# A change to a kernel

A Trainium2 kernel in raw Bass. Each change is traced through the code before it is run; then its result is given, and at the end why.

## The inputs

The reference program's inputs, by name, type and shape:

~~~text
x: float32 [2, 1024, 256]
cond_2048: float32 [2, 512]
cond_1024: float32 [2, 256]
mask_BxS_ik0: int32 [2, 1024]
mask_BxS_ff1: float32 [2, 1024]
L0_cond_ln_g: float32 [256]
L0_cond_ln_b: float32 [256]
L0_cond_ada_w: float32 [768, 512]
L0_cond_ada_b: float32 [768]
L0_cond_in_proj_w: float32 [1024, 256]
L0_cond_conv_w: float32 [512, 4]
L0_cond_conv_b: float32 [512]
L0_cond_x_proj_w: float32 [96, 512]
L0_cond_dt_proj_w: float32 [512, 64]
L0_cond_dt_proj_b: float32 [512]
L0_cond_A_log: float32 [512, 16]
L0_cond_D_param: float32 [512]
L0_cond_out_proj_w: float32 [256, 512]
L1_cond_norm1_g: float32 [256]
L1_cond_norm1_b: float32 [256]
L1_cond_norm2_g: float32 [256]
L1_cond_norm2_b: float32 [256]
L1_cond_Wx: float32 [512, 256]
L1_cond_bx: float32 [512]
L1_cond_Wz: float32 [512, 256]
L1_cond_bz: float32 [512]
L1_cond_Wf: float32 [256, 512]
L1_cond_bf: float32 [256]
L1_cond_Wada: float32 [768, 512]
L1_cond_bada: float32 [768]
L1_cond_Wc1: float32 [512, 512]
L1_cond_bc1: float32 [512]
L1_cond_Wc2: float32 [512, 512]
L1_cond_bc2: float32 [512]
L1_cond_Wdbc1: float32 [96, 512]
L1_cond_Wdt1: float32 [512, 64]
L1_cond_bdt1: float32 [512]
L1_cond_Alog1: float32 [512, 16]
L1_cond_Dp1: float32 [512]
L1_cond_Wdbc2: float32 [96, 512]
L1_cond_Wdt2: float32 [512, 64]
L1_cond_bdt2: float32 [512]
L1_cond_Alog2: float32 [512, 16]
L1_cond_Dp2: float32 [512]
L2_cond_norm_scale: float32 [256]
L2_cond_norm_bias: float32 [256]
L2_cond_Wq: float32 [256, 256]
L2_cond_bq: float32 [256]
L2_cond_Wk: float32 [256, 256]
L2_cond_bk: float32 [256]
L2_cond_Wv: float32 [256, 256]
L2_cond_bv: float32 [256]
L2_cond_film_emb_W: float32 [512, 512]
L2_cond_film_emb_b: float32 [512]
L2_cond_film_norm_scale: float32 [256]
L2_cond_film_norm_bias: float32 [256]
L2_cond_film_out_W: float32 [256, 256]
L2_cond_film_out_b: float32 [256]
L3_cond_norm_w: float32 [256]
L3_cond_norm_b: float32 [256]
L3_cond_q_w: float32 [256, 256]
L3_cond_q_b: float32 [256]
L3_cond_k_w: float32 [256, 256]
L3_cond_k_b: float32 [256]
L3_cond_v_w: float32 [256, 256]
L3_cond_v_b: float32 [256]
L3_cond_emb_w: float32 [512, 512]
L3_cond_emb_b: float32 [512]
L3_cond_sb_norm_w: float32 [256]
L3_cond_sb_norm_b: float32 [256]
L3_cond_out_w: float32 [256, 256]
L3_cond_out_b: float32 [256]
~~~

## The kernel

This version passes the check below. Parts that the changes do not touch are left out, as marked.

~~~python
import concourse.bass as bass
import concourse.mybir as mybir
from concourse.alu_op_type import AluOpType as ALU
from collections import namedtuple
from contextlib import ExitStack
F32 = mybir.dt.float32
BF16 = mybir.dt.bfloat16
I32 = mybir.dt.int32
ACT = mybir.ActivationFunctionType
AX = mybir.AxisListType
P = 128
BATCH = 2
SEQ = 1024
D = 256
DI = 512
NS = 16
RANK = 64
CONV = 4
HEADS = 16
HD = D // HEADS
EPS = 1e-5
KD = D // P
KE = DI // P
TT = SEQ // P
TC = 512
CHUNKS = SEQ // TC
XP = RANK + 2 * NS
TB = TC // P
RING = 5
# ... lines 30 to 39 left out
ADA = [768, 768, 512, 512]
# ... lines 41 to 45 left out
W1_X, W1_Z = 0, KD * DI
W1_C = KD * DI + KE * D
# ... lines 48 to 56 left out
QUADS = HEADS // QH
# ... lines 58 to 63 left out
WORK = [Chunk(0, b, 0, c, False, c == 1) for b in range(BATCH) for c in range(CHUNKS)]
# ... lines 65 to 70 left out
NK = len(WORK)
HALVES = 2 * NS
TOTAL = NK * HALVES
FRESH = [k for k, c in enumerate(WORK) if c.layer == 0 or not c.backward]
GATED = [k for k, c in enumerate(WORK) if c.layer == 0 or c.backward]
FIRSTS = [k for k, c in enumerate(WORK) if not c.second]
TURNS = [k for k in range(NK) if k == 0 or WORK[k].which != WORK[k - 1].which]
NORM = {}
for _k in FRESH:
# ... lines 80 to 95 stand in the diff
GROUPS += turn_groups(0) + [("xi", 0, e) for e in range(KE)] + head_groups(0) + turn_groups(1)
for _j in range(NK + 1):
    _k = _j + 1
# ... lines 99 to 104 stand in the diff
        GROUPS += [("ada", 1, i) for i in range(len(ADA_PIECES[1]))]
    if _fold in (0, 1):
        GROUPS += [("fold", _fold, 0)]
    if _j - 1 in GATED:
        GROUPS += [("out", _j - 1, i) for i in range(2)]
    if _j == NK - 1:
        GROUPS += [(name, 0, i) for name in ("2xT", "2q", "2v", "2kT") for i in range(4)]
# ... lines 112 to 117 stand in the diff
    if _k + 1 < NK and WORK[_k + 1].layer == 0:
        GROUPS += turn_groups(_k + 1)
G = {key: n for n, key in enumerate(GROUPS)}
TAKER = ["dve" if key[0] == "out" else "scan" if key[0] == "ahead" else "act" for key in GROUPS]
SIDES = [slice(0, P // 2), slice(P // 2, P)]
QUARTERS = [(q, bank, SIDES[bank ^ q], SIDES[bank]) for q in range(2) for bank in range(2)]
AHEAD = {HALVES * (k - 1) + (SILU0 if c.layer == 0 else SILU1) + 1: k for k, c in enumerate(WORK) if k and k in GATED}
def taken(n):
    return TAKER[:n + 1].count(TAKER[n])
def done(*key):
    return sum(t != "scan" for t in TAKER[:G[key] + 1])
class Beside:
    def __init__(self, steps):
        self.steps, self.at = steps, next(steps, None)
# ... lines 132 to 143 left out
    return sum((k[0] in OUTS) == (key[0] in OUTS) for k in STAGES[:T[key] + 1])
def build(nc, x, cond_t, cols_in, rows_in, ada_w, ada_b, w0, w1, wdt, w23, mask2_row, mask2_col, mask3_row, mask3_col,
          out):
    ctx = ExitStack()
    with ctx:
        def sb(name, shape, dt=F32):
            return ctx.enter_context(nc.sbuf_tensor(name, shape, dt))
        def sem(name):
            return ctx.enter_context(nc.semaphore(name))
# ... lines 153 to 155 left out
        wl1 = sb("wl1", [P, max(NW1, 4 * TT * D)])
        wdts = sb("wdts", [P, 3, DI])
        wl23 = sb("wl23", [P, 2, NWA])
        rows = sb("rows", [P, NROWS])
        ada = sb("ada", [P, BATCH, D])
        cols = sb("cols", [P, NCOLS])
        hbuf = sb("hbuf", [P, RING, 2, TC])
        cbuf = sb("cbuf", [P, CRING, TC])
        hlast = sb("hlast", [P, KE, NS])
        bcs = sb("bcs", [3 * 2 * NS, SEQ], BF16)
        ident = sb("ident", [P, P])
# ... lines 167 to 189 left out
        m3c = sb("m3c", [P, BATCH * TT])
        small = sb("small", [P, 6 * KD])
# ... lines 192 to 197 stand in the diff
        scr_mask = nc.dram_tensor("scr_mask", [BATCH, 3, SEQ], BF16)
        scr_max = nc.dram_tensor("scr_max", [JOBS, 3, UNITS, P], BF16)
        A, B, C, E, F = range(5)
# ... lines 201 to 211 left out
        wl23_flat = wl23[:, :, :].rearrange("p a n -> p (a n)")
# ... lines 213 to 219 left out
        ws = [block_of(slots[:, E, n * half:(n + 1) * half]) for n in range(2)]
# ... lines 221 to 228 left out
        xp_out = wl23_flat[0:XP, 1536:2048]
# ... lines 230 to 233 left out
        b_raw = wl23_flat[RANK:RANK + NS, 1536:2048]
        b_parts = [wdts[RANK:RANK + NS, n, 0:TC // 2].bitcast(BF16) for n in range(3)]
# ... lines 236 to 249 left out
        wx1 = wl1[:, W1_X:W1_Z].rearrange("p (k m) -> p k m", k=KD)
        wz1 = wl1[:, W1_Z:W1_C].rearrange("p (k m) -> p k m", k=KE)
        wc1 = wl1[:, W1_C:W1_XP].rearrange("p (d k m) -> p d k m", d=2, k=KE)
# ... lines 253 to 258 stand in the diff
            return xt[:, at:at + TB, :]
        def coefficient(c, e, n):
            at = (C_A if c.which == 0 else C_A1 + (c.which - 1) * KE * NS) + e * NS + n
            return cols[:, at:at + 1]
# ... lines 263 to 269 stand in the diff
        ld_small, ld_masks, ld_w0, ld_w1, ld_w23 = (sem(n) for n in ("ld_small", "ld_masks", "ld_w0", "ld_w1", "ld_w23"))
        ld_bias, bias_ready = sem("ld_bias"), sem("bias_ready")
        ld_rows, ld_adarows, ld_adacols = sem("ld_rows"), sem("ld_adarows"), sem("ld_adacols")
        made, consts_ready = sem("made"), sem("consts_ready")
        t_done, t_act, t_dve = sem("t_done"), sem("t_act"), sem("t_dve")
        dve_step, act_step, pool_step = sem("dve_step"), sem("act_step"), sem("pool_step")
        sct_ready, ada_ready, ada_stored = sem("sct_ready"), sem("ada_ready"), sem("ada_stored")
        cols_ready, a_ready, x_cols_ready = sem("cols_ready"), sem("a_ready"), sem("x_cols_ready")
        var_ready, std_ready, xn_ready = sem("var_ready"), sem("std_ready"), sem("xn_ready")
        grouped, taken_act, taken_dve = sem("grouped"), sem("taken_act"), sem("taken_dve")
        stats_ready, inverse_ready, nmr_ready, normed = sem("stats_ready"), sem("inverse_ready"), sem("nmr_ready"), sem("normed")
        cond_rows_ready, x1_ready, skip_added = sem("cond_rows_ready"), sem("x1_ready"), sem("skip_added")
        halo_ready, conv_ready, u_ready, z_ready = sem("halo_ready"), sem("conv_ready"), sem("u_ready"), sem("z_ready")
        b_hi, b_rest, b_mid, b_low = sem("b_hi"), sem("b_rest"), sem("b_mid"), sem("b_low")
        b_placed, c_stored, ld_c = sem("b_placed"), sem("c_stored"), [sem(f"ld_c{n}") for n in range(CRING)]
# ... lines 285 to 290 stand in the diff
        stored = sem("stored")
        ld_mask2, q_shifted, q_exp, qn_ready = sem("ld_mask2"), sem("q_shifted"), sem("q_exp"), sem("qn_ready")
        k_masked, k_exp, kn_ready = sem("k_masked"), sem("k_exp"), sem("kn_ready")
        outer_ready, h_ready, never_ready = sem("outer_ready"), sem("h_ready"), sem("never_ready")
        ld_mask3, mask_split, mask_stored = sem("ld_mask3"), sem("mask_split"), sem("mask_stored")
        qk_mid, qk_split, parts_stored, ones_stored = sem("qk_mid"), sem("qk_split"), sem("parts_stored"), sem("ones_stored")
        ld_stack = [sem(f"ld_stack{n}") for n in range(QUADS)]
        ld_max = [sem(f"ld_max{n}") for n in range(QUADS)]
        scored, maxed = sem("scored"), sem("maxed")
        max_found, max_turned, max_read = sem("max_found"), sem("max_turned"), sem("max_read")
        max_split, max_stored = sem("max_split"), sem("max_stored")
        quads_clear, v_quad_ready = sem("quads_clear"), sem("v_quad_ready")
        shifted, exped, weighed_v = sem("shifted"), sem("exped"), sem("weighed_v")
        o_out, o_turned, inverted, normalized = sem("o_out"), sem("o_turned"), sem("inverted"), sem("normalized")
# ... lines 305 to 365 left out
        def sync_attention(sp, load_mask2):
# ... lines 367 to 378 left out
            def load_stack(job):
                b, quad = job // QUADS, job % QUADS
                for r, pair in enumerate(TERMS):
                    for side in range(2):
                        src = scr_qk[b, side, pair[side]].rearrange("(g h d) t -> g d h t", g=QUADS, d=HD)[quad]
# ... lines 384 to 716 left out
        def vector_attention(dve, link, close_scans, add_last_out):
# ... lines 718 to 765 left out
            def split(side, b):
                name, src, parts = (("3q", q3T[b], q_parts[b]), ("3k", k3T[b], k_parts[b]))[side]
# ... lines 768 to 888 left out
        def _(sp):
# ... lines 890 to 900 left out
            def load_conditioning_rows():
                for b in range(BATCH):
                    src = scr_ada[b:b + 1, ADA0[1]:ADA0[1] + ADA[1]]
                    sp.dma_start(ada1[:, b, :], src.to_broadcast([P, ADA[1]])).then_inc(ld_adarows, 16)
            def load_film_columns():
                for layer in range(2):
                    for b in range(BATCH):
                        src = scr_ada[b, ADA0[2 + layer]:ADA0[2 + layer] + 2 * D].rearrange("(k p) -> p k", p=P)
                        sp.dma_start(f_ada[:, layer, b, :], src, allow_slow_non_contiguous=True).then_inc(ld_fcols, 16)
            def load_mask2(b):
                sp.dma_start(L2[b].mask, mask2_row[b:b + 1, :].to_broadcast([P, SEQ])).then_inc(ld_mask2, 16)
            def load_c(at):
# ... lines 913 to 918 left out
                sp.dma_start(cbuf[:, at % CRING, :], scr_c[k, n:n + 1, :].to_broadcast([P, TC])).then_inc(ld_c[at % CRING], 16)
            def spread_inputs(k):
                sp.wait_ge(taken_act, taken(G["xp", k, 0]))
                sp.dma_start(scr_c[k], xp_out[RANK + NS:XP, :]).then_inc(c_stored, 16)
                sp.wait_ge(b_hi, k + 1)
# ... lines 924 to 933 stand in the diff
                    sp.wait_ge(grouped, done("ada", 1, 3))
                    sp.dma_start(wl1[:, 0:NW1], w1).then_inc(ld_w1, 16)
                    load_conditioning_rows()
                    load_film_columns()
# ... lines 938 to 943 stand in the diff
                    sp.wait_ge(out_weights_ready, 2 * BATCH)
                    sp.wait_ge(skip_added, 2 * BATCH)
                    sp.wait_ge(b_placed, 48 * NK)
                    sp.wait_ge(c_stored, 16 * NK)
                    sp.dma_start(wl23[:, 0, :], w23[:, 0, :]).then_inc(ld_w23, 16)
                    sp.wait_ge(summed, HALVES * (j - 1) + NS + 2)
                    load_mask2(0)
                    yield 22
                    sp.wait_ge(summed, HALVES * j + NS + 1)
# ... lines 953 to 957 left out
            for b in range(BATCH):
                at = RANK + b * NS
                sp.dma_start(hflat[at:at + NS, 0:SEQ], mask3_row[b:b + 1, :].to_broadcast([NS, SEQ])).then_inc(ld_mask3, 16)
            sp.dma_start(w0s[:, 0:NW0], w0).then_inc(ld_w0, 16)
            sp.dma_start(wdts[0:RANK, :, :], wdt).then_inc(ld_w0, 16)
            sp.dma_start(bias_raw, rows_in[:, NROWS:].to_broadcast([3, NBIAS * D])).then_inc(ld_bias, 16)
            sp.dma_start(rows[:, :], rows_in[:, 0:NROWS].to_broadcast([P, NROWS])).then_inc(ld_rows, 16)
# ... lines 965 to 994 left out
        def _(pool):
# ... lines 996 to 1000 left out
            def rows_of(v):
                return v.rearrange("p (o d) -> p o d", o=1).to_broadcast([P, TB, D])
            def out_weights(n, src, gate):
                pool.tensor_tensor(w_gated[:, :, :], src, gate.rearrange("p (o d) -> p o d", o=1).to_broadcast([P, KE, D]),
                                   ALU.mult).then_inc(out_weights_ready, 1)
            def convolve(k):
# ... lines 1007 to 1013 stand in the diff
                taps, ws_last = xi[:, EP, :], w[:, EP, :]
                at = C_CONVW + EP * CONV
                link(pool.tensor_scalar(ws_last, taps[:, 3:3 + TC], cols[:, at + 3:at + 4],
                                        cols[:, C_CONVB + EP:C_CONVB + EP + 1], ALU.mult, ALU.add))
                for tap in range(CONV - 2, -1, -1):
                    yield 0
                    link(pool.tensor_scalar(tap_product, taps[:, tap:tap + TC], cols[:, at + tap:at + tap + 1], None, ALU.mult))
# ... lines 1021 to 1032 left out
            def skip(k):
                yield 0
                pool.wait_ge(normed, NORM[k][1] + 1)
                link(pool.tensor_tensor(x1, x1, rows_of(rows[:, R_BF:R_BF + D]), ALU.add))
                yield 0
                link(pool.tensor_tensor(x1, x1, rows_of(ada1[:, WORK[k].b, 2 * D:3 * D]), ALU.mult))
                yield 0
                pool.tensor_tensor(own_rows(k), own_rows(k), x1, ALU.add).then_inc(skip_added, 1)
# ... lines 1041 to 1047 stand in the diff
                    pool.wait_ge(weighed, HALVES * (k - 1) + 25)
# ... lines 1049 to 1055 stand in the diff
                pool.wait_ge(log_ready, k * KE + e + 1)
                pool.tensor_tensor(dt[:, e, :], dt[:, e, :], w[:, e, :], ALU.add).then_inc(dt_ready, 1)
            def input_of(k, e):
                dt, w = dts[k % 2], ws[k % 2]
                pool.wait_ge(dt_ready, k * KE + e + 1)
                pool.tensor_tensor(w[:, e, :], dt[:, e, :], u_now[:, e, :], ALU.mult).then_inc(w_ready, 1)
# ... lines 1062 to 1066 left out
            def beside(j):
# ... lines 1068 to 1071 left out
                if j in (2, 5, 9):
                    b = WORK[j].b
                    yield {2: 17, 5: 8, 9: 8}[j]
                    pool.wait_ge(grouped, done("out", {2: 1, 5: 3, 9: 7}[j], 1))
# ... lines 1076 to 1090 left out
                if k:
                    pool.wait_ge(weighed, HALVES * (k - 1) + 24)
                yield from split_b(k)
                yield 27
                for e in range(2):
# ... lines 1096 to 1101 stand in the diff
            pool.memset(zeros[:, :], 0.0).then_inc(made, 1)
            pool.memset(eps[:, :], EPS).then_inc(made, 1)
            pool.memset(ones[:, :], 1.0).then_inc(made, 1)
            pool.wait_ge(made, 6)
            pool.affine_select(out=ident[:, :], in_=ident[:, :], compare_op=ALU.not_equal, fill=1.0, base=0,
# ... lines 1107 to 1125 left out
            for j in range(NK):
                c = WORK[j]
                side = Beside(beside(j))
                for h in range(HALVES):
# ... lines 1130 to 1135 left out
                    hs = hbuf[:, at % RING, :, :]
# ... lines 1137 to 1142 left out
        def _(pe):
            def begin(*key):
                n = G[key]
                if n >= 2 and TAKER[n - 2] == "scan":
                    _, k, q = GROUPS[n - 2]
                    pe.wait_ge(scanned, 2 * next(at for at in AHEAD if AHEAD[at] == k) + q + 1)
                elif n >= 2:
                    pe.wait_ge(taken_dve if TAKER[n - 2] == "dve" else taken_act, taken(n - 2))
                return group_bank(key)
# ... lines 1152 to 1179 left out
            def project_out(k, at):
                src = zs[k % 2]
# ... lines 1182 to 1193 left out
            def turn(k):
                c = WORK[k]
                src = xn1 if c.layer else xn0
# ... lines 1197 to 1202 left out
            def from_x(name, k, e, w, at):
                src = xT[WORK[k].at if WORK[k].layer else 0]
# ... lines 1205 to 1219 left out
            def low_rank(k):
# ... lines 1221 to 1226 left out
                for e in range(KE):
                    if e == 2 and c.layer:
                        yield 22
                    if c.layer:
                        pe.wait_ge(taken_act, taken(G["u", k, e]))
                    last = pe.matmul(ps[0:XP, :], w[:, e, :], u_now[:, e, :], start=e == 0, stop=e == KE - 1)
                last.then_inc(grouped, 1)
            def steps_of(k, e):
                if e == 0:
                    pe.wait_ge(taken_act, taken(G["xp", k, 0]))
                pe.matmul(begin("dt", k, e), wdts[0:RANK, WORK[k].which, e * P:(e + 1) * P], xp_out[0:RANK, :],
                          start=True, stop=True).then_inc(grouped, 1)
            def head(k):
                c = WORK[k]
                if c.layer == 0:
# ... lines 1242 to 1245 left out
                    for e in range(KE):
                        yield 16 + e
                        from_x("z", k, e, w_in, DI + e * P)
                else:
                    if c.backward:
# ... lines 1251 to 1256 stand in the diff
                yield from low_rank(k)
                for e in range(2):
                    yield 24 + e
                    steps_of(k, e)
            def beside(j):
                k, d = j + 1, j - FOLDS
                first = k < NK and WORK[k].layer == 0
                if 0 <= j < NK:
# ... lines 1265 to 1270 stand in the diff
                    for e in range(KE):
                        yield 2 + e
# ... lines 1273 to 1283 left out
                if j == NK - 1:
                    yield from attention_inputs()
                if d in (0, 1):
# ... lines 1287 to 1292 stand in the diff
                    yield from head(k)
                if k + 1 < NK and WORK[k + 1].layer == 0:
                    yield 27
                    turn(k + 1)
            def attention_inputs():
# ... lines 1298 to 1300 left out
                for i in range(4):
# ... lines 1302 to 1306 left out
                    last.then_inc(grouped, 1)
                yield 13
                pe.wait_ge(ld_w23, 16)
                pe.wait_ge(taken_act, taken(G["2xT", 0, 3]))
                pe.wait_ge(bias_ready, 1)
                for name, at, wn, bias in (("2q", 13, w[:, 0], BQ2), ("2v", 18, w[:, 2], BV2)):
                    for i in range(4):
                        ps = begin(name, 0, i)
                        pe.matmul(ps, ones[:, :], bias_of(bias), start=True, stop=False, skip_group_check=True)
                        for q in range(2):
# ... lines 1317 to 1320 left out
                            if q:
                                last.then_inc(grouped, 1)
                            yield at + (2 * i + q + 2) // 2
                for i in range(4):
                    mt, side = divmod(i, 2)
                    ps = begin("2kT", 0, i)
                    for k in range(KD):
                        last = pe.matmul(ps, w[:, 1, k, mt * P:(mt + 1) * P], m.xT[:, k, side * 512:side * 512 + 512],
                                         start=k == 0, stop=k == KD - 1)
                        if k == KD - 1:
                            last.then_inc(grouped, 1)
                        yield 24 + i
# ... lines 1333 to 1344 stand in the diff
                if n == 0:
                    pe.wait_ge(y_free, 2 * k + p)
                    if p == 0:
                        pe.wait_ge(diag_ready, sum(t <= k for t in TURNS))
                    for q, bank, side, rows_of in QUARTERS:
                        e = 2 * p + q
                        pe.matmul(psum[side, bank, :], diag_d[rows_of, e, rows_of], u_now[rows_of, e, :],
# ... lines 1352 to 1360 left out
                last.then_inc(summed, 1)
# ... lines 1362 to 1369 left out
            for at in range(2):
                spread(at)
            for j in range(NK):
# ... lines 1373 to 1382 stand in the diff
                add_state(at)
            for _ in beside(NK):
                pass
            pe.wait_ge(taken_dve, TAKER.count("dve"))
            tensor_attention(pe)
        @block.scalar
        def _(act):
# ... lines 1390 to 1394 left out
            def take(*key):
                act.wait_ge(grouped, done(*key))
                return group_bank(key)
            def conditioning_out(n):
                for i, (at, size) in enumerate(ADA_PIECES[n]):
                    yield (7, 8, 8, 9)[i]
                    act.activation(adas[n][:, at - ADA0[n]:at - ADA0[n] + size], take("ada", n, i)[0:BATCH, 0:size],
                                   ACT.Identity).then_inc(taken_act, 1)
# ... lines 1403 to 1414 left out
            def turned_out(k):
# ... lines 1416 to 1419 left out
                for m in range(KD):
# ... lines 1421 to 1424 left out
                    act.activation(dst[:, m, :], take("xT", k, m), ACT.Identity, scale=scale, bias=bias).then_inc(taken_act, 1)
            def halo(k):
                if k:
                    act.wait_ge(conv_ready, k)
                    act.wait_ge(taken_act, taken(G["cv", k - 1, EP - 1]))
                src = xi[:, :, TC:TC + 3] if WORK[k].at else zeros[:, :].rearrange("p (e t) -> p e t", e=KE)
                act.activation(xi[:, :, 0:3], src, ACT.Identity).then_inc(halo_ready, 1)
                act.wait_ge(halo_ready, k + 1)
            def rows_out(k):
                ps = take("xp", k, 0)
                if k:
# ... lines 1436 to 1443 stand in the diff
                if c.layer == 0:
# ... lines 1445 to 1451 stand in the diff
            def step_exp(k, e):
                w = ws[k % 2]
                act.wait_ge(taken_act, taken(G["dt", k, e]))
                act.activation(w[:, e, :], w[:, e, :], ACT.Exp, scale=-1.0).then_inc(exp_ready, 1)
            def step_log(k, e):
                w = ws[k % 2]
                act.wait_ge(exp_ready, k * KE + e + 1)
                act.activation(w[:, e, :], w[:, e, :], ACT.Ln, bias=1.0).then_inc(log_ready, 1)
            def silus(k):
                act.preload_act_table_set("silu_and_others")
                if k in GATED:
                    act.wait_ge(taken_act, taken(G["z", k, KE - 1]))
                    z = zs[k % 2].rearrange("p e t -> p (e t)")
                    act.activation(z, z, ACT.Silu).then_inc(z_ready, 1)
                if WORK[k].layer == 0:
                    act.wait_ge(taken_act, taken(G["cv", k, EP - 1]))
                    act.wait_ge(conv_ready, k + 1)
                    if k:
                        act.wait_ge(summed, HALVES * (k - 1) + NS + 1)
# ... lines 1471 to 1480 left out
            def folded_bias(d):
# ... lines 1482 to 1485 left out
                last.then_inc(taken_act, 1)
            def folded_weights(d):
                take("fold", d, KD)
                for m in range(KD):
                    act.activation(wg1[d][:, m, :], take("fold", d, 1 + m), ACT.Identity).then_inc(taken_act, 1)
            def input_out(k, e):
                act.activation(xi[:, e, 3:TC + 3], take("xi", k, e), ACT.Identity).then_inc(taken_act, 1)
            def z_out(k, at, step, **kw):
                for e in range(KE):
# ... lines 1495 to 1497 left out
                    act.activation(zs[k % 2][:, e, :], take("z", k, e), ACT.Identity, **kw).then_inc(taken_act, 1)
            def ahead(k):
# ... lines 1500 to 1502 left out
                            decays(at, q)
            def head(k):
# ... lines 1505 to 1511 stand in the diff
                        yield 12 + 2 * e
                        act.activation(ws[k % 2][:, e, :], take("cv", k, e), ACT.Identity,
                                       bias=cols[:, C_CONVB + e:C_CONVB + e + 1]).then_inc(taken_act, 1)
# ... lines 1515 to 1522 left out
                else:
                    for e in range(KE):
                        yield (19, 19, 21, 21)[e]
                        if e == 0:
                            act.wait_ge(summed, HALVES * (k - 1) + NS + 1)
                        at = C_BC + (c.which - 1) * KE + e
                        act.activation(u_now[:, e, :], take("u", k, e), ACT.Identity, bias=cols[:, at:at + 1]).then_inc(taken_act, 1)
                yield 23
                rows_out(k)
                if k in TURNS:
# ... lines 1533 to 1539 stand in the diff
                step_in(k, 1)
                yield 27
                step_log(k, 0)
# ... lines 1543 to 1549 left out
            def attention_inputs():
# ... lines 1551 to 1557 left out
                for i in range(4):
                    k, side = divmod(i, 2)
                    yield 10 + i
                    act.activation(m.xT[:, k, side * 512:side * 512 + 512], take("2xT", 0, i), ACT.Identity,
                                   scale=cols[:, C_N + k:C_N + k + 1], bias=cols[:, C_N + KD + k:C_N + KD + k + 1]).then_inc(taken_act, 1)
# ... lines 1563 to 1575 left out
            def beside(j):
# ... lines 1577 to 1586 left out
                else:
# ... lines 1588 to 1598 left out
                    if k in FRESH and not first:
                        if k == FRESH[BATCH * CHUNKS]:
                            act.wait_ge(conv_ready, BATCH * CHUNKS)
                        else:
                            act.wait_ge(skip_added, FRESH.index(k) - BATCH * CHUNKS)
                        invert(k, 0)
                    if k == NK:
                        invert_tokens()
                    yield 4
# ... lines 1608 to 1614 stand in the diff
                    yield 6
                    if first:
# ... lines 1617 to 1619 left out
                if k >= NK:
# ... lines 1621 to 1625 left out
                if k in FRESH and not first:
# ... lines 1627 to 1632 left out
                    yield 13
                    normalize(k, 1, xn1, x1, range(TB))
# ... lines 1635 to 1640 stand in the diff
                    yield from z_out(k, 5, 2)
# ... lines 1642 to 1647 stand in the diff
                        invert(1, 0)
                        normalize(1, 0, xn0, own_rows(1), range(TB))
                    yield 28
                    turned_out(k + 1)
            def decays(at, q):
                k, h = divmod(at, HALVES)
                p, n = divmod(h, NS)
                e = 2 * p + q
                if h % NS == 0:
# ... lines 1657 to 1662 stand in the diff
                act.activation(decay_bank(at, q), dts[k % 2][:, e, :], ACT.Exp, scale=coefficient(WORK[k], e, n)).then_inc(decay, 1)
            def save(at):
                k, h = divmod(at, HALVES)
                p, n = divmod(h, NS)
                end = 0 if WORK[k].backward else TC - 1
                act.wait_ge(scanned, 2 * at + 2)
                act.activation(hlast[:, 2 * p:2 * p + 2, n:n + 1], hbuf[:, at % RING, :, end:end + 1], ACT.Identity).then_inc(saved, 1)
            def keep_sums(k, p):
                act.wait_ge(summed, HALVES * k + (p + 1) * NS)
                act.activation(y_forward[WORK[k].at][:, 2 * p:2 * p + 2, :], psum[:, 0:2, :], ACT.Identity).then_inc(y_free, 1)
# ... lines 1673 to 1701 left out
        def _(dve):
# ... lines 1703 to 1773 left out
            def beside(j):
# ... lines 1775 to 1795 left out
                if j - 1 in GATED:
# ... lines 1797 to 1800 left out
                    for i in range(2):
                        yield start + 2 * i
                        dve.wait_ge(grouped, done("out", j - 1, i))
# ... lines 1804 to 1806 left out
                if fresh:
                    yield 10
                    dve.wait_ge(x1_ready, FRESH.index(k) - BATCH * CHUNKS + 1)
# ... lines 1810 to 1819 left out
            def load(at):
                k, h = divmod(at, HALVES)
# ... lines 1822 to 1828 stand in the diff
                                  psum[:, 2 + at % 2:3 + at % 2, :].to_broadcast([P, 2, TC]), ALU.mult).then_inc(dbu, 1)
            def scan(at):
                k, h = divmod(at, HALVES)
                c, (p, n) = WORK[k], divmod(h, NS)
# ... lines 1833 to 1844 stand in the diff
                dve.wait_ge(summed, HALVES * k + (p + 1) * NS)
                z = zs[k % 2][:, 2 * p:2 * p + 2, :]
                dve.tensor_tensor(z, psum[:, 0:2, :], z, ALU.mult).then_inc(y_free, 1)
# ... lines 1848 to 1871 left out
            load(0)
            for j in range(NK):
# ... lines 1874 to 1880 stand in the diff
                        gate(j - 1, 1)
                    if h == NS + 1 and j in GATED:
                        gate(j, 0)
                    side.up_to(h)
                side.up_to(2 * HALVES)
            def close_scans():
                gate(NK - 1, 1)
            def add_last_out():
                for _ in beside(NK):
                    pass
                dve.wait_ge(taken_dve, TAKER.count("dve"))
            vector_attention(dve, link, close_scans, add_last_out)
def pack(inputs):
# ... lines 1894 to 1926 left out
    rows = np.concatenate([g1("norm1_g"), g1("norm1_b"), g1("bf"), g2("bq"), g2("bv"), g2("film_out_b"), g3("v_b"), g3("out_b")])[None]
# ... lines 1928 to 1959 left out
~~~

## The check

Each version is built for the chip and then run in the instruction-level simulator with its race detector on. The run must end, and the outputs must be finite and agree with the reference within bounds. A version can fail by a data race, a semaphore race, a deadlock, NaN or inf, wrong values, a read of memory that it has not written, or a refusal by the build. The simulator fills memory that was never written with NaN and refuses most reads of bytes that still belong to an earlier tile. The race detector takes semaphore waits and drains, with what follows from them, as order. Queue order serves between TensorE's matmuls and transposes, except in the row-tile case below; on another engine it does not order a compute instruction's write after an earlier compute instruction's read, whatever the distance. It also counts as data races, when nothing orders them, two engines on one PSUM bank and 32-partition quadrant, reads included; two matmuls from different row tiles of one tiling mode into one bank and quadrant; and two Pool instructions in which different Q7 cores both read or both write the same 16 partitions, the cores being counted from each operand's start partition. A wait on an engine's compute instruction covers its earlier compute instructions. Most reads of SBUF or PSUM bytes last written under another tensor's name are refused, padding included.

## Change 1, to the kernel above

~~~diff
--- before.py
+++ after.py
@@ -80,16 +80,27 @@
     NORM[_k] = [len(FRESH[:FRESH.index(_k)]) + sum(WORK[n].layer for n in FRESH[:FRESH.index(_k)]) + i
                 for i in range(1 + WORK[_k].layer)]
 N_LAST = sum(len(n) for n in NORM.values())
+PE_CHUNKS = range(5, NK - 1)
+PE_STATES = (6, 8, 10, 12)
+def by_matmul(at):
+    k, h = divmod(at, HALVES)
+    return k in PE_CHUNKS and h % NS in PE_STATES
+def loaded(at):
+    return sum(not by_matmul(n) for n in range(at + 1))
+def multiplied(at):
+    return sum(by_matmul(n) for n in range(at + 1))
 def head_groups(k):
     c = WORK[k]
     if c.layer == 0:
         names = [("cv", EP), ("z", KE), ("ahead", 2)]
     elif c.backward:
-        names = [("z", KE), ("ahead", 2), ("u", KE)]
+        names = [("z", KE), ("ahead", 2), ("wT", KE), ("u", KE)]
     else:
         names = [("u", KE)]
-    return [(name, k, i) for name, count in names + [("xp", 1), ("dt", 2)] for i in range(count)
-            if k or name != "ahead"]
+    groups = [(name, k, i) for name, count in names + [("xp", 1), ("dt", 2)] for i in range(count)
+              if k or name != "ahead"]
+    return [("wT", k - 1, i) if name == "wT" else (name, k, i) for name, k, i in groups
+            if name != "wT" or (k - 1 in PE_CHUNKS and i >= 2)]
 def turn_groups(k):
     return [("xT", k, m) for m in range(KD)]
 GROUPS = [("ada", 0, i) for i in range(len(ADA_PIECES[0]))]
@@ -99,6 +110,8 @@
     _first, _fold = _k < NK and WORK[_k].layer == 0, _j - FOLDS
     if _j < NK:
         GROUPS += [("dt", _j, e) for e in (2, 3)]
+    if _j in PE_CHUNKS:
+        GROUPS += [("wT", _j, e) for e in (0, 1)]
     if _first:
         GROUPS += [("xi", _k, e) for e in range(KE)]
     if _j == 0:
@@ -112,6 +125,8 @@
     if _fold in (0, 1):
         GROUPS += [("fold", _fold, 1 + m) for m in range(KD)]
     if _k in FRESH and not _first:
+        if _j in PE_CHUNKS:
+            GROUPS += [("wT", _j, e) for e in (2, 3)]
         GROUPS += turn_groups(_k)
     if _k < NK:
         GROUPS += head_groups(_k)
@@ -192,6 +207,7 @@
         head_scale = sb("head_scale", [P, 32])
         psum = ctx.enter_context(nc.psum_tensor("psum", [P, 8, 512], F32))
         scr_c = nc.dram_tensor("scr_c", [NK, NS, TC], F32)
+        scr_diag = nc.dram_tensor("scr_diag", [2, len(PE_STATES), P * (TC + 1)], F32)
         scr_ada = nc.dram_tensor("scr_ada", [BATCH, NADA], F32)
         scr_qk = nc.dram_tensor("scr_qk", [BATCH, 2, 3, D, SEQ], BF16)
         scr_ones = nc.dram_tensor("scr_ones", [1, P], BF16)
@@ -253,6 +269,12 @@
         wg1 = [wl1[:, W1_C + d * KE * DI:W1_C + d * KE * DI + KD * DI].rearrange("p (k m) -> p k m", k=KD) for d in range(2)]
         wxp1 = wl1[:, W1_XP:W1_F].rearrange("p (d k m) -> p d k m", d=2, k=KE)
         wf1 = wl1[:, W1_F:NW1].rearrange("p (k m) -> p k m", k=KE)
+        wT = wl1[:, W1_Z:W1_Z + TB * D].rearrange("p (j e) -> p j e", j=TB)
+        diag_b = [wl1[:, a:a + TC] for a in (W1_C + KD * DI, W1_C + KD * DI + TC, W1_C + 3 * KD * DI, W1_C + 3 * KD * DI + TC)]
+        no_b = wl23_flat[:, 3584:3584 + (TC + 1) // 3]
+        b_left = wdts[RANK:RANK + NS, 0:2, TC // 2:TC]
+        def in_two(rows):
+            return rows.rearrange("r (a t) -> r a t", a=2)
         def own_rows(k):
             c = WORK[k]
             at = c.b * TT + c.at * TB
@@ -263,7 +285,11 @@
         def group_bank(key):
             return psum[:, 4 + G[key] % 2, :]
         def decay_bank(at, q):
+            if by_matmul(at):
+                return hbuf[:, at % RING, q, :]
             return group_bank(("ahead", AHEAD[at], q)) if at in AHEAD else psum[:, 6 + q, :]
+        def product_bank(at, q):
+            return psum[:, 7 if q else 2 + at % 2, :]
         def way_of(c):
             return slice(None, None, -1) if c.backward else slice(None)
         ld_x, ld_ada = ([sem(f"{n}{i}") for i in range(2)] for n in ("ld_x", "ld_ada"))
@@ -285,6 +311,8 @@
         exp_ready, log_ready, dt_ready, w_ready = sem("exp_ready"), sem("log_ready"), sem("dt_ready"), sem("w_ready")
         diag_ready, conv_diag_ready, out_weights_ready = sem("diag_ready"), sem("conv_diag_ready"), sem("out_weights_ready")
         bcast, dbu, decay = sem("bcast"), sem("dbu"), sem("decay")
+        no_b_ready, diag_cleared, diag_stored = sem("no_b_ready"), sem("diag_cleared"), sem("diag_stored")
+        ld_diag, dbu_matmul = [sem(f"ld_diag{n}") for n in range(len(PE_STATES))], sem("dbu_matmul")
         scanned, weighed, summed = sem("scanned"), sem("weighed"), sem("summed")
         saved, y_free, x_done = sem("saved"), sem("y_free"), sem("x_done")
         ld_fcols, f_cols_ready, keep_ready = sem("ld_fcols"), sem("f_cols_ready"), sem("keep_ready")
@@ -924,10 +952,36 @@
                 sp.wait_ge(b_mid, k + 1)
                 sp.wait_ge(b_low, k + 1)
                 if k >= 2:
-                    sp.wait_ge(bcast, HALVES * (k - 1))
+                    sp.wait_ge(bcast, loaded(HALVES * (k - 1) - 1))
                 for n in range(3):
                     sp.dma_start(bcs[n * NS:(n + 1) * NS, k % 2 * TC:(k % 2 + 1) * TC], b_parts[n]).then_inc(b_placed, 16)
+            def store_diagonals(k):
+                for i, n in enumerate(PE_STATES):
+                    on_diagonal = scr_diag[k % 2, i:i + 1, :].rearrange("a (t x) -> a t x", x=TC + 1)[:, :, 0:TC]
+                    on_diagonal = on_diagonal.rearrange("a t (j p) -> a j t p", p=P)[:, :, :, 0:1]
+                    values = xp_out[RANK + n:RANK + n + 1, :].rearrange("a (j t o) -> a j t o", t=P, o=1)
+                    sp.dma_start(on_diagonal, values, allow_slow_non_contiguous=True).then_inc(diag_stored, 16)
+            def load_diagonals(k):
+                nth = k - PE_CHUNKS[0]
+                sp.wait_ge(diag_stored, 16 * len(PE_STATES) * (nth + 1))
+                if nth:
+                    sp.wait_ge(dbu_matmul, 2 * multiplied(k * HALVES - 1))
+                else:
+                    sp.wait_ge(grouped, done("fold", 1, KD))
+                for i in range(len(PE_STATES)):
+                    src = scr_diag[k % 2, i, 0:P * TC].rearrange("(t m) -> t m", m=TC)
+                    sp.dma_start(diag_b[i], src).then_inc(ld_diag[i], 16)
             def beside(j):
+                if j in PE_CHUNKS:
+                    yield 0
+                    load_diagonals(j)
+                if j == 1:
+                    yield 8
+                    sp.wait_ge(no_b_ready, 1)
+                    everything = scr_diag.rearrange("b i m -> (b i m)").rearrange("(p g c) -> p g c", p=P, c=(TC + 1) // 3)
+                    groups_of = 2 * len(PE_STATES) * 3
+                    src = no_b.rearrange("p (o c) -> p o c", o=1).to_broadcast([P, groups_of, (TC + 1) // 3])
+                    sp.dma_start(everything, src).then_inc(diag_cleared, 16)
                 if j == 0:
                     yield 12
                     store_conditioning(1)
@@ -938,6 +992,9 @@
                 if j + 1 < NK:
                     yield 26
                     spread_inputs(j + 1)
+                if j + 1 in PE_CHUNKS:
+                    sp.wait_ge(diag_cleared, 16)
+                    store_diagonals(j + 1)
                 if j == NK - 1:
                     yield 3
                     sp.wait_ge(grouped, done("dt", j, KE - 1))
@@ -1007,7 +1064,7 @@
                 c, w = WORK[k], ws[k % 2]
                 yield 0
                 if k >= 2:
-                    pool.wait_ge(dbu, HALVES * (k - 1))
+                    pool.wait_ge(dbu, loaded(HALVES * (k - 1) - 1))
                 elif k == 1:
                     pool.wait_ge(ada_ready, 2)
                 pool.wait_ge(taken_act, taken(G["xi", k, EP]))
@@ -1041,7 +1098,7 @@
             def split_b(k):
                 pool.wait_ge(b_hi, k + 1)
                 pool.wait_ge(taken_act, taken(G["xp", k, 0]))
-                pool.tensor_tensor(b_raw, b_raw, b_parts[0], ALU.subtract).then_inc(b_rest, 1)
+                pool.tensor_tensor(b_left, in_two(b_raw), in_two(b_parts[0]), ALU.subtract).then_inc(b_rest, 1)
                 pool.wait_ge(b_rest, k + 1)
                 yield 24
                 if k:
@@ -1049,7 +1106,7 @@
                 pool.wait_ge(b_mid, k + 1)
                 if k:
                     pool.wait_ge(b_placed, 48 * k)
-                pool.tensor_tensor(b_parts[2], b_raw, b_parts[1], ALU.subtract).then_inc(b_low, 1)
+                pool.tensor_tensor(in_two(b_parts[2]), b_left, in_two(b_parts[1]), ALU.subtract).then_inc(b_low, 1)
                 pool.wait_ge(b_low, k + 1)
             def step_of(k, e):
                 dt, w = dts[k % 2], ws[k % 2]
@@ -1096,6 +1153,7 @@
                     step_of(k, e)
                 for e in range(2):
                     input_of(k, e)
+            pool.memset(no_b, 0.0).then_inc(no_b_ready, 1)
             pool.memset(ident[:, :], 0.0).then_inc(made, 1)
             pool.memset(pick[:, :], 0.0).then_inc(made, 1)
             pool.memset(heads[:, :], 1.0).then_inc(made, 1)
@@ -1251,6 +1309,10 @@
                         for e in range(KE):
                             yield 4 + 2 * e
                             from_x("z", k, e, wx1, e * P)
+                        if k - 1 in PE_CHUNKS:
+                            yield 16
+                            for e in (2, 3):
+                                turn_w(k - 1, e)
                     for e in range(KE):
                         yield (17, 18, 20, 20)[e]
                         from_x("u", k, e, wg1[c.which - 1], e * P)
@@ -1265,6 +1327,10 @@
                     for e in (2, 3):
                         yield e - 2
                         steps_of(j, e)
+                if j in PE_CHUNKS:
+                    for e in range(2):
+                        yield 2 + e
+                        turn_w(j, e)
                 if first:
                     if j < 0:
                         turn(0)
@@ -1287,6 +1353,10 @@
                     yield 10
                     yield from fold_weights(d)
                 if k in FRESH and not first:
+                    if j in PE_CHUNKS:
+                        yield 14
+                        for e in (2, 3):
+                            turn_w(j, e)
                     yield 15
                     turn(k)
                 if k < NK:
@@ -1333,12 +1403,38 @@
             def spread(at):
                 k, h = divmod(at, HALVES)
                 n = h % NS
-                if at >= 2:
-                    pe.wait_ge(dbu, at - 1)
+                before = max((m for m in range(at % 2, at, 2) if not by_matmul(m)), default=None)
+                if by_matmul(at - 2):
+                    pe.wait_ge(scanned, 2 * (at - 2) + 1)
+                elif at >= 2:
+                    pe.wait_ge(dbu, loaded(before))
                 if h == 0:
                     pe.wait_ge(b_placed, 48 * (k + 1))
                 pe.matmul(psum[:, 2 + at % 2, :], pick[:, n:n + 1].to_broadcast([3 * NS, P]),
                           bcs[0:3 * NS, k % 2 * TC:(k % 2 + 1) * TC], start=True, stop=True).then_inc(bcast, 1)
+            def turn_w(k, e):
+                pe.wait_ge(w_ready, k * KE + e + 1)
+                ps = begin("wT", k, e)
+                for i in range(TB):
+                    last = pe.transpose(ps[:, i * P:(i + 1) * P], ws[k % 2][:, e, i * P:(i + 1) * P], ident[:, :])
+                last.then_inc(grouped, 1)
+            def product(at, q):
+                k, h = divmod(at, HALVES)
+                p, n = divmod(h, NS)
+                i = PE_STATES.index(n)
+                pe.wait_ge(taken_act, taken(G["wT", k, 2 * p + q]))
+                pe.wait_ge(ld_diag[i], 16 * (k - PE_CHUNKS[0] + 1))
+                if q:
+                    pe.wait_ge(scanned, 2 * (at - 1) + 2)
+                else:
+                    before = max(m for m in range(at % 2, at, 2) if not by_matmul(m))
+                    pe.wait_ge(dbu, loaded(before))
+                    if by_matmul(at - 2):
+                        pe.wait_ge(scanned, 2 * (at - 2) + 1)
+                for j in range(TB):
+                    last = pe.matmul(product_bank(at, q)[:, j * P:(j + 1) * P], wT[:, j, q * P:(q + 1) * P], diag_b[i][:, j * P:(j + 1) * P],
+                                     start=True, stop=True)
+                last.then_inc(dbu_matmul, 1)
             def add_state(at):
                 k, h = divmod(at, HALVES)
                 c, (p, n) = WORK[k], divmod(h, NS)
@@ -1373,10 +1469,16 @@
                 side = Beside(beside(j))
                 for h in range(HALVES):
                     at = j * HALVES + h
-                    if at + 2 < TOTAL:
+                    if by_matmul(at - 1):
+                        spread(at + 1)
+                    if by_matmul(at):
+                        product(at, 1)
+                    elif at + 2 < TOTAL and not by_matmul(at + 2):
                         spread(at + 2)
                     if at >= 2:
                         add_state(at - 2)
+                    if by_matmul(at + 1):
+                        product(at + 1, 0)
                     side.up_to(h)
                 side.up_to(2 * HALVES)
             for at in range(TOTAL - 2, TOTAL):
@@ -1436,8 +1538,13 @@
                     act.wait_ge(b_placed, 48 * k)
                     act.wait_ge(c_stored, 16 * k)
                     act.wait_ge(b_low, k)
+                    if k - 1 in PE_CHUNKS:
+                        act.wait_ge(diag_stored, 16 * len(PE_STATES) * (k - PE_CHUNKS[0]))
                 act.activation(b_parts[0], ps[RANK:RANK + NS, :], ACT.Identity).then_inc(b_hi, 1)
                 act.activation(xp_out, ps[0:XP, :], ACT.Identity).then_inc(taken_act, 1)
+            def turned_w(k, e):
+                act.activation(wT[:, :, e % 2 * P:(e % 2 + 1) * P], take("wT", k, e).rearrange("p (j e) -> p j e", j=TB),
+                               ACT.Identity).then_inc(taken_act, 1)
             def step_in(k, e):
                 c, dt, w = WORK[k], dts[k % 2], ws[k % 2]
                 column = (C_BDT + (c.which - 1) * KE if c.layer else C_DTB) + e
@@ -1445,7 +1552,7 @@
                     act.wait_ge(u_ready, k + 1)
                     act.wait_ge(ada_stored, 32 if k else 16)
                 elif k >= 2:
-                    act.wait_ge(dbu, HALVES * (k - 1))
+                    act.wait_ge(dbu, loaded(HALVES * (k - 1) - 1))
                 ps, bias = take("dt", k, e), cols[:, column:column + 1]
                 act.activation(w[:, e, :], ps, ACT.Abs, bias=bias)
                 act.activation(dt[:, e, :], ps, ACT.Relu, bias=bias).then_inc(taken_act, 1)
@@ -1505,7 +1612,7 @@
                 c = WORK[k]
                 if c.layer == 0:
                     if k >= 2:
-                        act.wait_ge(dbu, HALVES * (k - 1))
+                        act.wait_ge(dbu, loaded(HALVES * (k - 1) - 1))
                     elif k == 1:
                         act.wait_ge(ada_ready, 2)
                     for e in range(EP):
@@ -1533,7 +1640,7 @@
                     skip_diagonals(k)
                 yield 25
                 act.wait_ge(b_rest, k + 1)
-                act.activation(b_parts[1], b_raw, ACT.Identity).then_inc(b_mid, 1)
+                act.activation(in_two(b_parts[1]), b_left, ACT.Identity).then_inc(b_mid, 1)
                 step_in(k, 0)
                 yield 26
                 step_exp(k, 0)
@@ -1608,7 +1715,11 @@
                     if first:
                         input_out(k, 1)
                     step_exp(j, 3)
+                    if j in PE_CHUNKS:
+                        turned_w(j, 0)
                     yield 5
+                    if j in PE_CHUNKS:
+                        turned_w(j, 1)
                     if first:
                         input_out(k, 2)
                     step_log(j, 3)
@@ -1635,6 +1746,10 @@
                     if d in (0, 1):
                         yield 14
                         folded_weights(d)
+                    if j in PE_CHUNKS:
+                        yield 15
+                        for e in (2, 3):
+                            turned_w(j, e)
                     yield 16
                     turned_out(k)
                 elif c.backward:
@@ -1642,6 +1757,10 @@
                     yield SILU1
                     ahead(k)
                     silus(k)
+                    if j in PE_CHUNKS:
+                        yield 17
+                        for e in (2, 3):
+                            turned_w(j, e)
                 yield from head(k)
                 if k + 1 < NK and WORK[k + 1].layer == 0:
                     if j < 0:
@@ -1657,6 +1776,8 @@
                     act.wait_ge(dt_ready, k * KE + e + 1)
                 if at in AHEAD:
                     act.wait_ge(taken_act, taken(G["ahead", AHEAD[at], q] - 2))
+                elif by_matmul(at):
+                    act.wait_ge(summed, at - RING + 1)
                 elif at:
                     before = at - 2 if at - 1 in AHEAD else at - 1
                     act.wait_ge(scanned, 2 * before + q + 1)
@@ -1822,7 +1943,7 @@
                 p, n = divmod(h, NS)
                 if n == 0:
                     dve.wait_ge(w_ready, k * KE + 2 * p + 2)
-                dve.wait_ge(bcast, at + 1)
+                dve.wait_ge(bcast, loaded(at))
                 if at >= RING:
                     dve.wait_ge(summed, at - RING + 1)
                 dve.tensor_tensor(hbuf[:, at % RING, :, :], ws[k % 2][:, 2 * p:2 * p + 2, :],
@@ -1833,12 +1954,16 @@
                 way = way_of(c)
                 if c.second and h == 0:
                     dve.wait_ge(saved, (FIRSTS.index(k - 1) + 1) * HALVES)
-                dve.wait_ge(dbu, at + 1)
+                if not by_matmul(at):
+                    dve.wait_ge(dbu, loaded(at))
                 for q in range(2):
                     e = 2 * p + q
                     dve.wait_ge(decay, 2 * at + q + 1)
                     hs = hbuf[:, at % RING, q, way]
-                    dve.tensor_tensor_scan(hs, decay_bank(at, q)[:, way], hs, hlast[:, e, n:n + 1] if c.second else 0.0,
+                    if by_matmul(at):
+                        dve.wait_ge(dbu_matmul, 2 * multiplied(at - 1) + q + 1)
+                    inputs = product_bank(at, q)[:, way] if by_matmul(at) else hs
+                    dve.tensor_tensor_scan(hs, decay_bank(at, q)[:, way], inputs, hlast[:, e, n:n + 1] if c.second else 0.0,
                                            ALU.mult, ALU.add).then_inc(scanned, 1)
             def gate(k, p):
                 dve.wait_ge(z_ready, GATED.index(k) + 1)
@@ -1874,7 +1999,7 @@
                 side = Beside(beside(j))
                 for h in range(HALVES):
                     at = j * HALVES + h
-                    if at + 1 < TOTAL:
+                    if at + 1 < TOTAL and not by_matmul(at + 1):
                         load(at + 1)
                     scan(at)
                     if h == 1 and j - 1 in GATED:
~~~

### Trace

1. Hunks, in order.
- Constants: `PE_CHUNKS`, `PE_STATES`, and the counters `by_matmul`, `loaded`, `multiplied`. "wT" groups enter `GROUPS` (banks 4/5).
- DRAM `scr_diag`. `wT` and `diag_b` in `wl1`, `no_b` in `wl23`, `b_left` in `wdts`.
- `decay_bank` becomes `hbuf` for matmul steps. `product_bank` is bank 2+at%2 or bank 7.
- New semaphores: `no_b_ready`, `diag_cleared`, `diag_stored`, `ld_diag`, `dbu_matmul`.
- SP: clear, store and load of the diagonals; the `bcast` wait is rescaled.
- Pool: `dbu` wait rescaled, `split_b` through `b_left`, memset of `no_b`.
- PE: `turn_w`, `product`, a new `spread` guard, a new loop order.
- ACT: `turned_w`, rescaled waits, `decays` for matmul steps.
- DVE: `load` skipped on matmul steps and waiting `bcast` at `loaded(at)`; `scan` takes its input from PSUM.

2. Does the diagonal addressing hold? With rows of 513, the element at t*513+128j equals t*512+(128j+t), so the reload with rows of 512 puts B at row t, column 128j+t. The last one is 127*513+384 = 65535, inside 128*512 = 65536. The clear covers 2*4*128*513 = 525312 elements, which is 128*24*171, and `groups_of` is 24. It holds.

3. Is the product right? `turn_w` puts [t, channel] blocks in the bank and `turned_w` copies them to `wT[:, j, ...]`. A matmul computes lhsT.T @ rhs, so block j gives w[channel, t]*B[t]. The four matmuls with `start=True` use disjoint columns and accumulate nothing, so clearing the bank's bits does no harm.

4. Are the regions in `wl1` free? `wT` spans 1024..2048, the old `wz1`. `diag_b` starts at W1_C+1024 and W1_C+3072, past each `wg1[d]` of 1024 columns. The first load waits `done("fold", 1, KD)`. The values of FOLDS and of most of lines 221 to 249 are left out, so `no_b` and `b_left` cannot be checked against hidden neighbours.

5. Is `wT`, with only two halves, overwritten too early? The products of h=12 are issued before `turn_w` of e=2 (yield 14 or 16), and ACT's `take` waits that group's `grouped`. The wait covers earlier PE instructions, so this closes.

6. Does ACT's decay write into `hbuf` meet earlier readers? For at=166, `act.wait_ge(summed, at - RING + 1)` is 162, the sum of state 161, which used the same slot. PE's reads are covered. DVE then reads the decay and writes the same place in one scan, after the `decay` wait.

7. Bank 7: `product(at,1)` waits `scanned` at 2*(at-1)+2, so the decay of at-1, q=1, has been consumed. `decays(at+1,1)` waits `scanned` at 2*at+2. This closes too.

8. Now the PE loop by hand in chunk j=5, base 160. Matmul steps are h = 6, 8, 10, 12, 22, 24, 26, 28. One `bcast` increment per earlier state gives 160 before this chunk's own.
- h=3 does spread(165), so states 160..165 give bcast 166.
- h=4: at+2=166 is a matmul step, so no spread.
- h=5: spread(167), bcast 167, then `product(166,0)`.
- h=6: `product(166,1)`, and the `elif` is not entered.
- h=7: `if by_matmul(at - 1): spread(at + 1)` is true for at-1=166, so it calls spread(168).

9. Is spread(168) intended to be skipped? The first branch exists to make up for the spread that step h=6 missed, but at+2 = 168 is itself a matmul step, because 8 is in `PE_STATES`. The branch has no `not by_matmul(at + 1)`, unlike the `elif`. Inside `spread` nothing returns early: it waits `scanned` at 2*166+1, writes bank 2 and does `.then_inc(bcast, 1)`. The bank contents do no harm, since `product(168,0)` overwrites them on the same engine. The count is another matter.

10. Counts: the extra spread brings bcast to 168, and then spread(169), issued at h=7 by the `elif`, brings it to 169. `load(169)` waits `loaded(169)` = 160 + 10 - 2 = 168. So it passes on the extra spread(168), before spread(169) into bank 3 is known to be complete.

11. Does another wait close it?
- `load(169)` waits `summed` at 169-5+1 = 165, which is `add_state(164)`, issued at h=6, before the h=7 spreads.
- `scan(168)` with its `dbu_matmul` wait comes after `load(169)` in the DVE loop.
- `scan(167)` waits the decays of 167. ACT's waits for those rest on scan 166, whose `dbu_matmul` covers `product(166,1)` of h=6 at the latest.
- The DVE side work at j=5 shows no `grouped` wait for a gated j-1, since chunk 4 is a forward one. Chunk kinds are on left-out lines, but a `grouped` wait placed at h=2..6 would not cover h=7 either.

Nothing printed orders the read of `psum[:, 3, :]` in `load(169)` after PE's write.

12. It grows: h=9 adds spread(170) and h=11 adds spread(172), so `load(171)` and later ones wait a count two or three too low. At h=13 spread(174) is a proper one, but the surplus of three stays. The second half adds three more per chunk. With a surplus of two or more, a load can pass before its own spread is even issued and read an older row. SP's `bcast` wait before overwriting `bcs` is weakened as well.

13. Could it hang instead? A surplus only lets waits pass earlier. spread(168) at h=7 needs scan 166 q=0, whose `product(166,0)` was issued at h=5, so PE goes on. A sole incrementing engine in queue order makes no semaphore race of it.

14. Ranking: the surplus in `bcast` is certain on every schedule and first bites at step 169, as a PE write and a DVE read of bank 3 with no order between them. Wrong values could follow, but the race detector should meet the unordered pair first. The unseen overlays of `no_b` and `b_left` are only possibilities. The forecast is a data race on the broadcast bank.

Verdict before the run: it fails with a data race (chance of passing: 5 in 100).

### Result

The version failed with a data race.

~~~text
PsumBankConflict: PSUM bank conflict (core 0): DVE READ(psum) and the earlier PE WRITE(psum) both use PSUM bank 3, partitions 0-31, and nothing orders them: the earlier instruction is PE instruction #1253 and engine DVE is only synchronized with PE instructions through #1252.
Prior Instruction I-4685 :  PE Matmult wait:S[dbu]>=167 out=[dt.float32@psum_set+1536:[[4096, 128], [1, 512]]] in=[dt.bfloat16@bcs_set+512:[[1024, 48], [1, 512]], dt.bfloat16@pick_set+9:[[16, 48], [0, 128]]] start_tensor_calc=True stop_tensor_calc=True tile_size=(64, 128) tile_position=(0, 0)  update:S[bcast]++1
Current Instruction I-16807 : DVE TensorTensor wait:S[summed]>=165 out=[dt.float32@hbuf_set+4096:[[5120, 128], [1, 1024]]] in=[dt.float32@slots_set+14336:[[20480, 128], [1, 1024]], dt.float32@psum_set+1536:[[4096, 128], [0, 2], [1, 512]]] op=AluOpType.mult  update:S[dbu]++1
~~~

## Trying a fix

Steps 9 and 10 found it: spread(168) is surplus, so `load(169)`, the DVE instruction waiting `summed` >= 165, reads bank 3 beside spread(169), PE #1253 with `dbu` >= 167. The postponed call needs the `elif`'s guard; changing `loaded` would keep a needless broadcast.

~~~diff
--- before.py
+++ after.py
@@ -1470,5 +1470,5 @@
                 for h in range(HALVES):
                     at = j * HALVES + h
-                    if by_matmul(at - 1):
+                    if by_matmul(at - 1) and not by_matmul(at + 1):
                         spread(at + 1)
                     if by_matmul(at):
~~~

Each state outside the matmul set is now spread once, in order: 167, 169, 171, 173, then the postponed 174 and 175. `load(169)` waits `bcast` 168, which only spread(169) supplies. No wait asks for the removed increments, and bank 2 stays guarded by `product`'s own waits, so a deadlock is unlikely. The remaining risk is a fault hidden until now, chiefly the overlays of `no_b`, `b_left` and `wT` on left-out neighbours. Chance of passing: 77 in 100.

The patched version passed the check.

The run confirms the count: with the guard, `bcast` grows only for states that `loaded` counts, and the check ends clean; the patched version was not run on a chip. The patch cures the fault. It gives up only the broadcasts of states that take no `load`, so the matmul path of the change stays whole. No other printed place needs the same mending. The overlays that the forecast doubted raised nothing in the check.

## Why change 1 failed

The rule is the code's own count: a wait on a counter covers one particular producer call only if every increment up to it is one that the count includes. Before the change PE made one spread per state and `load` waited `at + 1`, so the two agreed by construction. `loaded` keeps that agreement only while matmul states make no spread.

A chip is exposed too (not run). The Trainium skill's PSUM page says a TensorE write and a VectorE read on one bank and quadrant at once raise `PSUM_COLLISION` and spoil data; a stale row can also be read.

The trace in hindsight. The forecast before the first run was right, and steps 9 and 10 decided it; both hold. Step 12's growth also recounts: the extra spreads are 168, 170 and 172, then three more in the chunk's second half. The patched version has none, so its `bcast` waits, including the one on SP before `bcs` is overwritten, are exact.

Step 4's open doubt about `no_b` and `b_left` rested on left-out lines; the patched version keeps those lines and the check raised nothing there, which settles nothing for a chip.

To carry over. When some steps of a software pipeline stop producing and waits are rescaled by a counting function, list the producer calls, above all where two skipped steps lie as far apart as the producer runs ahead (two steps here), and check that each increment is one the function counts.
